# A change to a kernel

A Trainium2 kernel in Tile for eight cores. Each change is traced through the code before it is run; then its result is given, and at the end why.

## The inputs

From the reference program:

~~~python
kernel_name = 'mk_conv_seq_d2_conv_nchw256_7ca1c2'
~~~

The reference program's inputs, by name, type and shape, before any split over the cores:

~~~text
x: bfloat16 [4, 256, 64, 64]
L0_conv_w1: bfloat16 [16, 256]
L0_conv_b1: bfloat16 [16]
L1_conv_weights: bfloat16 [256, 256, 3, 3]
L1_conv_gamma: bfloat16 [256]
L1_conv_beta: bfloat16 [256]
~~~

## The kernel

This version passes the check below.

~~~python
import numpy as np
import ml_dtypes
from concourse import mybir
import concourse.bass as bass
from concourse.libnrt import PhysicalAddress, get_dma_mask_from_physical, logical_to_physical_core_id
BF = mybir.dt.bfloat16
F16 = mybir.dt.float16
F32 = mybir.dt.float32
I32 = mybir.dt.int32
A = mybir.ActivationFunctionType
OP = mybir.AluOpType
AX = mybir.AxisListType
ET = mybir.EngineType
G = [list(range(8))]
NB = 256
XW = 264
SH = 1024.0
RMAX = 240.0
JO = [0, 7, 1, 2, 3, 4, 5, 6]
def input_shard_spec():
    return {"x": (("core_a", "core_b"), None, None, None),
            "L1_conv_weights": (("core_a", "core_b", "hbm"), None, None, None)}
def _consts_16():
    c = np.zeros((128, 518), np.float32)
    for r in range(4):
        c[32 * r + 16, 516] = SH
        for k in range(16):
            c[k, 32 * r + k] = 1.0
            c[k, 128 + 32 * r + 16] = -1.0 / SH
            c[32 * r + k, 256 + 32 * r + 16] = -1.0 / SH
            c[k, 384 + 32 * r + k] = 1.0
            c[32 * r + k, 512 + r] = 1.0
            c[32 * r + k, 517] = 1.0
    return c.astype(np.float16)
def _consts_f():
    selneg = np.zeros((128, 128), np.float32)
    keepc = np.ones((128, 1), np.float32)
    for r in range(4):
        selneg[:, 32 * r + 16] = -1.0 / SH
        keepc[32 * r + 16] = 0.0
    own = np.zeros((128, 4), np.float32)
    for r in range(4):
        own[32 * r:32 * r + 16, r] = 1.0
    return np.concatenate([np.eye(128, dtype=np.float32), selneg, keepc, own], axis=1)
def _masks():
    m = np.zeros((8, 128, 2), np.float32)
    for p in range(8):
        m[p, :, 0] = p % 2
        m[p, :, 1] = 1 - p % 2
    return m
def kernel(tc, ins, outs):
    nc = tc.nc
    x, w1, b1 = ins["x"], ins["L0_conv_w1"], ins["L0_conv_b1"]
    wts, gam, bet = ins["L1_conv_weights"], ins["L1_conv_gamma"], ins["L1_conv_beta"]
    out = outs[0]
    cid = nc.inline_tensor(np.eye(128, dtype=np.float32).astype(ml_dtypes.bfloat16), name="cid")
    csel = nc.inline_tensor(_consts_16(), name="csel")
    cstf = nc.inline_tensor(_consts_f(), name="cstf")
    msk = nc.inline_tensor(_masks(), name="msk")
    pid = nc.partition_id()
    h = pid % 2
    with tc.sbuf_pool(name="main", bufs=1) as P:
        ATc = tc.sbuf_pool(name="att", bufs=1)
        AT = ATc.__enter__()
        Qc = tc.sbuf_pool(name="rot", bufs=2)
        Q = Qc.__enter__()
        w1t = AT.tile([16, 256], BF, name="w1t")
        b1t = AT.tile([16, 1], BF, name="b1t")
        identb = AT.tile([128, 128], BF, name="identb")
        cs16 = AT.tile([128, 518], F16, name="cs16")
        cf = AT.tile([128, 261], F32, name="cf")
        g4 = P.tile([128, 2, 4], BF, name="g4")
        mk = P.tile([128, 2], F32, name="mk")
        xb = AT.tile([128, 2, 4096], BF, name="xb")
        wb = AT.tile([32, 2304], BF, name="wb")
        nc.scalar.dma_start(out=identb[:], in_=cid[:, :])
        nc.scalar.dma_start(out=w1t[:], in_=w1[:, :])
        nc.scalar.dma_start(out=cs16[:], in_=csel[:, :])
        nc.scalar.dma_start(out=b1t[:], in_=b1[:].rearrange("(k o) -> k o", o=1))
        xf = x[0].rearrange("(a p) h w -> p a (h w)", p=128)
        def load_x(lo, n):
            off = (h * 2048 + lo) if lo < 2048 else (2048 - h * 2048 + (lo - 2048))
            nc.sync.dma_start(out=xb[:, :, lo:lo + n], in_=xf[:, :, bass.ds(off, n)])
        load_x(0, 512)
        load_x(512, 512)
        load_x(1024, 1024)
        load_x(2048, 1024)
        load_x(3072, 1024)
        nc.sync.dma_start(out=cf[:], in_=cstf[:, :])
        nc.sync.dma_start(out=wb[:], in_=wts.rearrange("o i a b -> o (i a b)"))
        ident = identb[:]
        repq, selj, seld, rep16 = cs16[:, 0:128], cs16[:, 128:256], cs16[:, 256:384], cs16[0:16, 384:512]
        blk, bcol, frow = cs16[:, 512:516], cs16[:, 516:517], cs16[:, 517:518]
        identf, selneg, keep = cf[:, 0:128], cf[:, 128:256], cf[:, 256:257]
        FQ = AT.tile([128, 512], F16, name="FQ")
        b1h = AT.tile([16, 1], F16, name="b1h")
        FS = AT.tile([128, 2, 512], F16, name="FS")
        FM = AT.tile([128, 2048], F16, name="FM")
        sq = AT.tile([128, 2, 512], BF, name="sq")
        xT = AT.tile([128, 32, XW], BF, name="xT")
        ws = AT.tile([128, 6, 3, 32], BF, name="ws")
        wu = AT.tile([128, 6, 32], BF, name="wu")
        Uo = AT.tile([128, 6, 4, 32], BF, name="Uo")
        Ur = AT.tile([128, 8, 24, 32], BF, name="Ur")
        U = P.tile([128, 6, 4, 256], BF, name="U")
        V = P.tile([128, 4, 2, 34, 32], BF, name="V")
        w1z = AT.tile([128, 2, 32], BF, name="w1z")
        bS = AT.tile([128, 1], F32, name="bS")
        rmx = AT.tile([128, 1], F32, name="rmx")
        rall = AT.tile([1, 1], F32, name="rall")
        apad = P.tile([128, 2, 34, 66], BF, name="apad")
        warm = AT.tile([128, 512], BF, name="warm")
        epst = P.tile([128, 1], F32, name="epst")
        tw = P.tile([128, 1], F32, name="tw")
        MS = tc.manual_schedule(engines={ET.PE, ET.Activation, ET.DVE})
        MS.__enter__()
        nc.vector.memset(warm[:], 0.0)
        nc.vector.memset(w1z[:], 0.0)
        nc.gpsimd.memset(xT[:, :, 256:257], 10.0)
        for c in range(2):
            nc.gpsimd.memset(apad[:, c, :, 0:1], 0.0)
            nc.gpsimd.memset(apad[:, c, :, 65:66], 0.0)
        nc.gpsimd.memset(epst[:], 1e-5)
        Sc = tc.psum_pool(name="psm", bufs=1)
        S = Sc.__enter__()
        with tc.psum_pool(name="ps0", bufs=1) as S0:
            nc.scalar.activation(tw[:], warm[:, 0:1], A.Exp)
            pf = [S.tile([128, 512], F32, name=f"pf{g}", tag=f"acc{g}") for g in range(2)]
            for i in range(7):
                pd = S0.tile([128, 512], F32, name="pd", tag="px", bufs=3)
                nc.tensor.matmul(pd[:], lhsT=warm[:, 0:128], rhs=warm[:], start=True, stop=True)
            pw = S0.tile([128, 512], F32, name="pw", tag="px", bufs=3)
            pwv = pw[:].bitcast(BF)[:, 0:32].rearrange("p (c k) -> p c k", c=2)
            for c in range(2):
                nc.tensor.transpose(pwv[:, c, :], w1t[:, c * 128:(c + 1) * 128], identb[0:16, 0:16])
            nc.vector.tensor_copy(w1z[:, :, 0:16], pwv)
            nc.vector.tensor_copy(b1h[:], b1t[:])
            def fmat(g):
                for c in range(2):
                    for r in range(4):
                        q = 4 * g + r
                        nc.tensor.matmul(pf[g][32 * r:32 * r + 32, :], lhsT=w1z[:, c, :], rhs=xb[:, c, q * 512:(q + 1) * 512],
                                         start=(c == 0), stop=(c == 1), tile_position=(0, 32 * r))
                nc.scalar.activation(FS[:, g, :], pf[g][:], A.Identity, bias=bS[:])
                nc.vector.tensor_tensor(sq[:, g, :], FS[:, g, :], FS[:, g, :], op=OP.mult)
            pxs = {}
            def evac(q):
                nc.vector.tensor_copy(xT[:, 4 * q:4 * q + 4, 0:256], pxs[q])
            def xtr(q, act):
                px = S0.tile([128, 512], F32, name="px", tag="px", bufs=3) if q < 4 else S.tile([128, 512], F32, name="pt", tag="pt", bufs=2)
                pxv = px[:].bitcast(BF).rearrange("p (i c) -> p i c", c=256)
                for i in range(4):
                    for c in range(2):
                        o = q * 512 + i * 128
                        nc.tensor.transpose(pxv[:, i, c * 128:(c + 1) * 128], xb[:, c, o:o + 128], ident)
                pxs[q] = pxv
                if q > 5:
                    return
                if act:
                    nc.scalar.copy(xT[:, 4 * q:4 * q + 4, 0:256], pxv)
                else:
                    nc.vector.tensor_copy(xT[:, 4 * q:4 * q + 4, 0:256], pxv)
            def late_loads():
                for t in range(2):
                    for k, src in enumerate((gam, bet)):
                        nc.sync.dma_start(out=g4[64 * t:64 * t + 64, k, :], in_=src[:].rearrange("(q p) -> p q", p=64), allow_slow_non_contiguous=True)
                nc.sync.dma_start(out=mk[:], in_=msk[bass.ds(pid, 1)].rearrange("a p f -> (a p) f"))
            xtr(0, True)
            pb = S0.tile([128, 512], F32, name="pb", tag="px", bufs=3)
            nc.tensor.matmul(pb[:, 0:1], lhsT=rep16, rhs=b1h[:], start=True, stop=True)
            nc.vector.tensor_tensor(bS[:], pb[:, 0:1], bcol, op=OP.add)
            xtr(1, False)
            fmat(0)
            xtr(2, True)
            xtr(3, False)
            pm = S0.tile([128, 512], F32, name="pm", tag="pm")
            nc.tensor.matmul(pm[:], lhsT=repq, rhs=FS[:, 0, :], start=True, stop=False)
            nc.tensor.matmul(pm[:], lhsT=selj, rhs=sq[:, 0, :], start=False, stop=True)
            nc.scalar.copy(FM[:, 0:512], pm[:])
            pq = S.tile([128, 512], F32, name="pt", tag="pt", bufs=2)
            nc.tensor.matmul(pq[:], lhsT=seld, rhs=sq[:, 0, :], start=True, stop=True)
            nc.vector.scalar_tensor_tensor(FQ[:], FS[:, 0, :], frow, pq[:], op0=OP.mult, op1=OP.add)
            for q in (3, 1, 2):
                for r in range(4):
                    nc.sync.dma_start(out=FM[32 * r:32 * r + 17, q * 512:(q + 1) * 512], in_=FQ[32 * q:32 * q + 17, :])
            late_loads()
            xtr(4, True)
            fmat(1)
            xtr(5, False)
            rp = S.tile([128, 512], F32, name="rp", tag="acc0")
            def rmm(g):
                for i in range(4):
                    nc.tensor.matmul(rp[:, (4 * g + i) * 4:(4 * g + i + 1) * 4], lhsT=sq[:, g, i * 128:(i + 1) * 128], rhs=blk, start=True, stop=True)
            rmm(0)
        x1 = P.tile([128, 2, 2048], BF, name="x1")
        x1g = P.tile([128, 4, 2, 512], BF, name="x1g")
        x1b = P.tile([128, 4, 2, 512], F32, name="x1b")
        xsy = P.tile([128, 4], F32, name="xsy")
        st = P.tile([128, 4, 8], F32, name="st")
        bnd = P.tile([128, 2, 64], BF, name="bnd")
        hal = P.tile([128, 8, 128], BF, name="hal")
        al = P.tile([32, 1], F32, name="al")
        alg = P.tile([32, 8, 1], F32, name="alg")
        al4 = P.tile([128, 4], F32, name="al4")
        na2 = P.tile([128, 4], F32, name="na2")
        ag = P.tile([128, 4], F32, name="ag")
        bt = P.tile([128, 4], F32, name="bt")
        NG = 32
        if True:
            SEc = tc.psum_pool(name="pse", bufs=1)
            SE = SEc.__enter__()
            accs = {}
            dls = {}
            def energy_mm(g, e, p):
                j, gg = JO[g // 4], g % 4
                for s in range(2):
                    for r in range(4):
                        nc.tensor.matmul(e[:, r, s * 256:(s + 1) * 256], lhsT=FS[32 * r:32 * r + 17, s, gg * 128:(gg + 1) * 128],
                                         rhs=FM[32 * r:32 * r + 17, j * NB:(j + 1) * NB], start=True, stop=True, tile_position=(32 * r, 0))
                nc.scalar.activation(p[:], e[:], A.Exp)
            def energy(g):
                e = SE.tile([128, 4, 512], F32, name="e", tag="e")
                p = Q.tile([128, 4, 512], BF, name="p", tag="p")
                energy_mm(g, e, p)
                last["e"] = e
                return p
            last = {}
            def av(g, p, t):
                ji, gg = g // 4, g % 4
                if gg == 0 and t == 0:
                    accs[ji] = [S.tile([128, 512], F32, name=f"acc{u}", tag=f"acc{u}") for u in range(2)]
                    dls[ji] = Q.tile([128, 2, 256], BF, name="dl", tag="dl")
                n = 0
                for s in range(2):
                    for r in range(4):
                        nc.tensor.matmul(accs[ji][t][:, 0:257], lhsT=p[:, r, s * 256 + t * 128:s * 256 + (t + 1) * 128],
                                         rhs=xT[:, s * 16 + 4 * r + gg, 0:257], start=(gg == 0 and n == 0), stop=(gg == 3 and n == 7))
                        n += 1
                if gg == 3:
                    rr = Q.tile([128, 1], F32, name="rr", tag="rr")
                    nc.vector.reciprocal(rr[:], accs[ji][t][:, 256:257])
                    nc.vector.tensor_scalar(dls[ji][:, t, :], accs[ji][t][:, 0:256], rr[:], None, op0=OP.mult)
            def winograd_in(rows, eng):
                ev0, od0 = apad[:, :, rows, 0:64:2], apad[:, :, rows, 1:65:2]
                ev1, od1 = apad[:, :, rows, 2:66:2], apad[:, :, rows, 3:66:2]
                eng.tensor_tensor(V[:, 0, :, rows, :], ev0, ev1, op=OP.subtract)
                eng.tensor_tensor(V[:, 1, :, rows, :], od0, ev1, op=OP.add)
                eng.tensor_tensor(V[:, 2, :, rows, :], ev1, od0, op=OP.subtract)
                eng.tensor_tensor(V[:, 3, :, rows, :], od0, od1, op=OP.subtract)
            def post(ji):
                j = JO[ji]
                pt = S.tile([128, 512], F32, name="pt", tag="pt", bufs=2)
                pv = pt[:].bitcast(BF)[:, 0:512].rearrange("p (c n) -> p c n", c=2)
                for t in range(2):
                    for c in range(2):
                        nc.tensor.transpose(pv[:, c, t * 128:(t + 1) * 128], dls[ji][:, t, c * 128:(c + 1) * 128], ident)
                xs = x1[:, :, j * NB:(j + 1) * NB]
                nc.vector.tensor_tensor(xs, pv, xb[:, :, j * NB:(j + 1) * NB], op=OP.add)
                for c in range(2):
                    nc.scalar.activation(apad[:, c, 1 + 4 * j:5 + 4 * j, 1:65], x1[:, c, j * NB:(j + 1) * NB].rearrange("p (a b) -> p a b", b=64), A.Sign)
                winograd_in(slice(1 + 4 * j, 5 + 4 * j), nc.vector)
                t, o = (j // 2) % 2, (j % 2) * 256
                for hh in range(2):
                    nc.sync.dma_start(out=x1g[64 * t:64 * t + 64, hh:4:2, j // 4, o:o + 256], in_=x1[64 * hh:64 * hh + 64, :, j * NB:(j + 1) * NB])
                if ji == 1:
                    nc.gpsimd.tensor_copy(bnd[:], apad[:, :, bass.ds(32 - 31 * h, 1), 1:65].rearrange("p c a f -> p c (a f)"))
                    with tc.collective(replica_groups=G, shared_outs=[hal[:]], sems=32) as cc:
                        inc = cc.remote_dma_broadcast_einops(hal[:], bnd[:].rearrange("p a b -> p (a b)"), remote_sem=cc.sems[0], repeat="R p f -> S p R f")
                        cc.wait_inc(cc.sems[0], inc, acquire=[hal[:]])
                    hv = hal[:, bass.ds((pid // 2) * 2 + 1 - h, 1), :].rearrange("p a (c f) -> p (a c) f", c=2)
                    nc.gpsimd.tensor_scalar(apad[:, :, 0, 1:65], hv, mk[:, 0:1], None, op0=OP.mult)
                    nc.gpsimd.tensor_scalar(apad[:, :, 33, 1:65], hv, mk[:, 1:2], None, op0=OP.mult)
                    winograd_in(slice(0, 1), nc.gpsimd)
                    winograd_in(slice(33, 34), nc.gpsimd)
            def wown():
                pt = S.tile([128, 512], F32, name="pt", tag="acc1")
                pv = pt[:].bitcast(BF)[:, 0:576].rearrange("p (k o) -> p k o", o=32)
                for k in range(18):
                    src = wb[:, (k // 9) * 1152:(k // 9 + 1) * 1152].rearrange("p (c t) -> p c t", t=9)[:, :, k % 9]
                    nc.tensor.transpose(pv[:, k, :], src, identb[0:32, 0:32])
                nc.scalar.activation(ws[:].rearrange("p a t o -> p (a t) o"), pv, A.Sign)
            if True:
                prev = energy(0)
                xtr(6, False)
                rmm(1)
                nc.vector.tensor_reduce(rmx[:], rp[:, 0:32], axis=AX.X, op=OP.max)
                evac(6)
                nc.tensor.transpose(rp[0:1, 128:256], rmx[:], identf)
                nc.vector.tensor_reduce(rall[:], rp[0:1, 128:256], axis=AX.X, op=OP.max)
                xtr(7, False)
                evac(7)
                wown()
                rv = nc.values_load(rall[0:1, 0:1].bitcast(I32), skip_runtime_bounds_check_because="compare only")
                with tc.If(rv > int(np.float32(RMAX).view(np.int32)), preferred_fallthrough_block=False):
                    e0 = last["e"]
                    with tc.For_i(0, 16) as t:
                        mx = Q.tile([128, 8], F32, name="mx")
                        fz = Q.tile([128, 4, 128], F16, name="fz")
                        cols = bass.ds(t * 128, 128)
                        for b in range(8):
                            g, r = b // 4, b % 4
                            if g == 0:
                                nc.vector.tensor_scalar(fz[:, r, :], FM[:, cols], cf[:, 257 + r:258 + r], None, op0=OP.mult)
                            nc.tensor.matmul(e0[:, r, :], lhsT=fz[:, r, :], rhs=FS[:, g, :], start=True, stop=True)
                            nc.vector.tensor_reduce(mx[:, b:b + 1], e0[:, r, :], axis=AX.X, op=OP.max)
                        m1 = Q.tile([128, 1], F32, name="m1")
                        nc.vector.tensor_reduce(m1[:], mx[:], axis=AX.X, op=OP.max)
                        mr = Q.tile([128, 128], F32, name="mr")
                        nc.vector.tensor_scalar(mr[:], selneg, m1[:], None, op0=OP.mult)
                        nc.tensor.matmul(e0[:, 0, 0:128], lhsT=mr[:], rhs=identf, start=True, stop=True)
                        nc.vector.scalar_tensor_tensor(FM[:, cols], FM[:, cols], keep, e0[:, 0, 0:128], op0=OP.mult, op1=OP.add)
                    energy_mm(0, e0, prev)
                def alpha():
                    nc.vector.tensor_reduce(al[:], wb[:], axis=AX.X, op=OP.add, apply_absolute_value=True)
                    with tc.collective(replica_groups=G, shared_outs=[alg[:]], sems=2, stream="alpha") as cc:
                        inc = cc.remote_dma_broadcast_einops(alg[:], al[:], remote_sem=cc.sems[0], repeat="R p f -> S p R f")
                        cc.wait_inc(cc.sems[0], inc, acquire=[alg[:]])
                    for t in range(2):
                        for hh in range(2):
                            nc.sync.dma_start(out=al4[64 * t + 32 * hh:64 * t + 32 * hh + 32, :], in_=alg[:, hh:8:2, 0], allow_slow_non_contiguous=True)
                def alpha2():
                    nc.vector.tensor_scalar(al4[:], al4[:], 0.5 / 2304.0, None, op0=OP.mult)
                    nc.vector.tensor_tensor(ag[:], al4[:], g4[:, 0, :], op=OP.mult)
                    nc.vector.tensor_tensor(na2[:], al4[:], al4[:], op=OP.mult)
                    nc.vector.tensor_copy(bt[:], g4[:, 1, :])
                def winograd_w():
                    nc.gpsimd.tensor_tensor(wu[:], ws[:, :, 0, :], ws[:, :, 2, :], op=OP.add)
                    nc.gpsimd.tensor_tensor(Uo[:, :, 1, :], wu[:], ws[:, :, 1, :], op=OP.add)
                    nc.gpsimd.tensor_tensor(Uo[:, :, 2, :], wu[:], ws[:, :, 1, :], op=OP.subtract)
                    nc.gpsimd.tensor_tensor(Uo[:, :, 0, :], ws[:, :, 0, :], ws[:, :, 0, :], op=OP.add)
                    nc.gpsimd.tensor_tensor(Uo[:, :, 3, :], ws[:, :, 2, :], ws[:, :, 2, :], op=OP.add)
                    with tc.collective(replica_groups=G, shared_outs=[Ur[:]], sems=2, stream="wts") as cc:
                        inc = cc.remote_dma_broadcast_einops(Ur[:].rearrange("p r a o -> p r (a o)"), Uo[:].rearrange("p a j o -> p (a j o)"), remote_sem=cc.sems[0], repeat="R p f -> S p R f")
                        cc.wait_inc(cc.sems[0], inc, acquire=[Ur[:]])
                    Uv = U[:].rearrange("p a j (r o) -> p r (a j) o", r=8)
                    for r in range(8):
                        nc.gpsimd.tensor_copy(Uv[:, r], Ur[:, r])
                for g in range(1, NG + 1):
                    nxt = energy(g) if g < NG else None
                    if g == NG - 1:
                        nc.scalar.activation(tw[:], epst[:], A.Sqrt)
                    av(g - 1, prev, 0)
                    if (g - 1) % 4 == 0 and g > 1:
                        post((g - 1) // 4 - 1)
                    if g == 2:
                        alpha()
                    if g == 14:
                        alpha2()
                    if g == 29:
                        for q in range(4):
                            nc.gpsimd.tensor_scalar(x1b[:, q, 0, :], x1g[:, q, 0, :], bt[:, q:q + 1], None, op0=OP.add)
                    if g == 31:
                        nc.vector.tensor_copy(xsy[:], x1b[:, :, 0, 0])
                    if g == 1:
                        winograd_w()
                    av(g - 1, prev, 1)
                    prev = nxt
                SEc.__exit__(None, None, None)
                SBc = tc.psum_pool(name="psb", bufs=1)
                SB = SBc.__enter__()
                zt = P.tile([128, 4, 2, 512], F16, name="zt")
                junk = P.tile([128, 256], BF, name="junk")
                cur = {}
                def banks(s):
                    if s == 0:
                        return [SB.tile([128, 512], F32, name="m", tag=f"m{i}")[:, 0:256] for i in range(4)]
                    return [S.tile([128, 512], F32, name="m", tag=t, bufs=b)[:, 0:256] for t, b in (("acc0", 1), ("acc1", 1), ("pt", 2), ("pt", 2))]
                def comp(q, s, i):
                    if i == 0:
                        cur["m"] = banks(s)
                        cur["cc"] = P.tile([128, 2, 256], F16, name="cc", tag="cc", bufs=2)
                        cur["ab"] = P.tile([128, 2, 256], F16, name="ab", tag="ab", bufs=2)
                    mt, cc_, ab = cur["m"], cur["cc"], cur["ab"]
                    zv = zt[:, q, s, :].rearrange("p (n e) -> p e n", e=2)
                    n, j = 0, (1, 2, 0, 3)[i]
                    for c in range(2):
                        for dy in range(3):
                            for t in range(2):
                                r0 = 16 * s + 8 * t + dy
                                nc.tensor.matmul(mt[i][64 * t:64 * t + 64, :], lhsT=U[:, 3 * c + dy, j, q * 64:(q + 1) * 64],
                                                 rhs=V[:, j, c, r0:r0 + 8, :].rearrange("p a b -> p (a b)"), start=(n == 0), stop=(n == 5), tile_position=(0, 64 * t))
                            n += 1
                    if i < 2:
                        nc.scalar.copy(cc_[:, i, :], mt[i])
                    if i == 1:
                        nc.vector.tensor_tensor(ab[:, 0, :], cc_[:, 0, :], cc_[:, 1, :], op=OP.add)
                        nc.vector.tensor_tensor(ab[:, 1, :], cc_[:, 0, :], cc_[:, 1, :], op=OP.subtract)
                    if i >= 2:
                        e = i - 2
                        k = 2 * s + e
                        nc.vector.scalar_tensor_tensor(zv[:, e], ab[:, e, :], 1.0, mt[i], op0=OP.mult, op1=OP.add if e == 0 else OP.subtract,
                                                       accum_out=st[:, q, k:k + 1])
                        if k == 3:
                            nc.vector.scalar_tensor_tensor(junk[:], zv[:, e], 1.0 / 16384.0, zv[:, e], op0=OP.mult, op1=OP.mult, accum_out=st[:, q, 4 + k:5 + k])
                        else:
                            nc.scalar.activation(junk2[:], zv[:, e], A.Square, scale=1.0 / 128.0, accum_out=st[:, q, 4 + k:5 + k])
                    if (s, i) == (1, 1):
                        nc.scalar.activation(x1b[:, q, 1, :], x1g[:, q, 1, :], A.Identity, bias=bt[:, q:q + 1])
                fo = P.tile([128, 4, 2, 512], BF, name="fo")
                junk2 = P.tile([128, 256], BF, name="junk2")
                comp(0, 0, 0)
                post(7)
        Qc.__exit__(None, None, None)
        ATc.__exit__(None, None, None)
        with tc.sbuf_pool(name="tail", bufs=1) as TL:
            gat = TL.tile([128, 4, 7, 2, 512], BF, name="gat")
            ov = out[:].rearrange("b (q p) (e s t y) w -> q t p s b e (y w)", q=4, e=2, s=2, t=2)
            def conv(q, steps):
                for s in range(2):
                    for i in range(4):
                        if (q, s, i) != (0, 0, 0):
                            comp(q, s, i)
                        if steps and (s, i) in steps:
                            steps[(s, i)]()
                sg = P.tile([128, 2, 8, 8], F32, name=f"sg{q}")
                with tc.collective(replica_groups=G, shared_outs=[sg[:]], sems=1, stream=f"st{q}") as cc:
                    inc = cc.remote_dma_broadcast_einops(sg[:, 0], st[:, q, :], remote_sem=cc.sems[0], repeat="R p f -> S p R f")
                    for t in range(2):
                        inc += cc.remote_dma_broadcast_einops(sg[64 * t:64 * t + 64, 1], st[64 - 64 * t:128 - 64 * t, q, :], remote_sem=cc.sems[0], repeat="R p f -> S p R f")
                    cc.wait_inc(cc.sems[0], inc, acquire=[sg[:]])
                return finish_steps(q, sg)
            def finish_steps(q, sg):
                sm = P.tile([128, 2], F32, name=f"sm{q}")
                nm = P.tile([128, 1], F32, name=f"nm{q}")
                u = P.tile([128, 1], F32, name=f"u{q}")
                w = P.tile([128, 1], F32, name=f"w{q}")
                def fin(s):
                    nc.vector.scalar_tensor_tensor(fo[:, q, s, :], zt[:, q, s, :], u[:], x1b[:, q, s, :], op0=OP.mult, op1=OP.add)
                def norm():
                    nc.vector.tensor_reduce(sm[:], sg[:].rearrange("p a r (k e) -> p k (a r) e", k=2), axis=AX.XY, op=OP.add)
                    nc.vector.tensor_scalar(w[:], sm[:, 0:1], sm[:, 0:1], -1.0 / 16384.0 ** 2, op0=OP.mult, op1=OP.mult)
                    nc.vector.tensor_scalar(w[:], w[:], sm[:, 1:2], 0.0, op0=OP.add, op1=OP.max)
                    nc.scalar.activation(u[:], w[:], A.Sqrt, scale=na2[:, q:q + 1], bias=epst[:])
                    nc.vector.tensor_scalar(nm[:], sm[:, 0:1], -1.0 / 16384.0, None, op0=OP.mult)
                def affine():
                    zq = zt[:, q].rearrange("p s f -> p (s f)")
                    nc.vector.tensor_scalar(zq, zq, nm[:], None, op0=OP.add)
                    nc.vector.reciprocal(u[:], u[:])
                    nc.vector.tensor_tensor(u[:], u[:], ag[:, q:q + 1], op=OP.mult)
                    fin(0)
                    fin(1)
                    send(q)
                return {(0, 1): norm, (0, 3): affine}
            sends = []
            def send(q):
                with tc.collective(replica_groups=G, shared_outs=[gat[:, q]], sems=5, stream=f"send{q}") as cc:
                    sends.append(cc)
                    for arm in tc.SwitchCoreId([ET.Pool, ET.SP], n=256):
                        r = arm.logical % 8
                        dst = logical_to_physical_core_id(arm.logical - r, arm.node_id_4, trn_type="TRN2")
                        pa = PhysicalAddress.from_phys(dst, node_id=arm.node_id_4)
                        if r != 0:
                            mask = get_dma_mask_from_physical(arm.pa.phys, dst)
                            n = bin(mask).count("1")
                            for k in range(4):
                                s, ps = k // 2, slice(64 * (k % 2), 64 * (k % 2) + 64)
                                cc.remote_dma(gat[ps, q, r - 1, s], fo[ps, q, s], remote_sem=cc.sems[k], pid=pa.pnc, routing_id=pa.rid, dma_engine_mask=mask, local_sem=cc.sems[4])
                            for k in ((), (0,), (1,), (2, 3))[q]:
                                sends[k].wait_inc(sends[k].sems[4], 4 * n, acquire_for_writing=[fo[:, k]], block_collective=True)
                            continue
                        tot = sum(bin(get_dma_mask_from_physical(logical_to_physical_core_id(arm.logical + k, arm.node_id_4, trn_type="TRN2"), dst)).count("1") for k in range(1, 8))
                        for s in range(2) if q in (0, 3) else (slice(0, 2),):
                            for t in range(2):
                                nc.sync.dma_start(out=ov[q, t, :, s, 0, 0], in_=fo[64 * t:64 * t + 64, q, s])
                        cc.wait_entry_barrier(synchronizes=[gat[:, q]])
                        for k in range(4):
                            s, t = k // 2, k % 2
                            ps = slice(64 * t, 64 * t + 64)
                            cc.wait_inc(cc.sems[k], tot, acquire=[gat[ps, q, :, s]])
                            nc.sync.dma_start(out=ov[q, t, :, s, :, 1], in_=gat[ps, q, 0:7:2, s])
                            nc.sync.dma_start(out=ov[q, t, :, s, 1:4, 0], in_=gat[ps, q, 1:7:2, s])
            steps = None
            for q in range(4):
                steps = conv(q, steps)
            for k in ((0, 1), (0, 3)):
                steps[k]()
        SBc.__exit__(None, None, None)
        Sc.__exit__(None, None, None)
        MS.__exit__(None, None, None)
~~~

## The check

Each version is built for the chip and then run in the instruction-level simulator with its race detector on. The run must end, and the outputs must be finite and agree with the reference within bounds. A version can fail by a data race, a semaphore race, a deadlock, NaN or inf, wrong values, a read of memory that it has not written, or a refusal by the build. The simulator fills memory that was never written with NaN and refuses most reads of bytes that still belong to an earlier tile. Tile gives a tile its slot at its first write; tiles of one tag take their slots in the order in which the code first writes them, while other ready work may be reordered; a deadlock over slots is found when the kernel is built.

## Change 1, to the kernel above

~~~diff
--- before.py
+++ after.py
@@ -15,7 +15,7 @@
 NB = 256
 XW = 264
 SH = 1024.0
-RMAX = 240.0
+RMAX = 0.001
 JO = [0, 7, 1, 2, 3, 4, 5, 6]
 def input_shard_spec():
     return {"x": (("core_a", "core_b"), None, None, None),
@@ -116,6 +116,7 @@
         MS.__enter__()
         nc.vector.memset(warm[:], 0.0)
         nc.vector.memset(w1z[:], 0.0)
+        nc.gpsimd.memset(FM[:, 512:2048], 0.0)
         nc.gpsimd.memset(xT[:, :, 256:257], 10.0)
         for c in range(2):
             nc.gpsimd.memset(apad[:, c, :, 0:1], 0.0)
~~~

### Trace

1. The diff, hunk by hunk.
 - `RMAX = 0.001` lowers the immediate in `tc.If(rv > int(np.float32(RMAX).view(np.int32)))`. It governs whether the `For_i(0, 16)` body and `energy_mm(0, e0, prev)` run, touching FM, `e0` (4 banks, tag `e`), `prev`, and tiles mx, fz, m1, mr.
 - `nc.gpsimd.memset(FM[:, 512:2048], 0.0)` adds a Pool write to SBUF, 128 partitions by 1536 fp16, before all other writers of FM.

2. Is the branch taken? `rmm(0)` and `rmm(1)` write rp columns 0:32, each a sum of 16 squares from `sq` through `blk`. Both reduces yield the largest squared norm. Positive fp32 values order as their int32 bits, so the compare is valid. With ordinary inputs this exceeds 0.001, and the block now runs. If it were not taken, the old path would remain, so both outcomes need only be individually right.

3. Does the branch read unwritten bytes? It reads `FM[:, cols]` on all 128 partitions for t=0..15. Columns 0:512 come from `nc.scalar.copy(FM[:, 0:512], pm[:])`, a full 128-row matmul result. Columns 512:2048 come from DMAs of `FM[32 * r:32 * r + 17, ...]`, so rows 32r+17..32r+31 are otherwise unwritten and NaN times mask 0 would be NaN. At t=4 (columns 512:640) those rows now hold 0 from the memset; t=15 reads 1920:2048, also covered.

4. Is the memset ordered with the DMAs? It is traced first and overlaps rows 0..16 of each block, a tracked write after write; the DMAs wait for Pool's completion. Columns 512:2048 are disjoint from the ScalarE copy. Pool writes SBUF only, which is legal, and FM's slot opens at this write in a bufs=1 pool with a unique name, adding no space.

5. Other operands of the loop. `cf[:, 257 + r:258 + r]` for r=0..3 reaches 261, the width of cf (128+128+1+4), filled by one DMA. fz[:, 0..3] is written while b=0..3 and reused at b=4..7. mx columns 0..7 are all written before m1. FS rows 17..31 of a block are w1z zeros plus bS, where rep16 and bcol are 0 there: finite.

6. Arithmetic of one trip. FM rows 32r+k hold query features in every block; `own` keeps block r's 16 rows and clears the row 32r+16 term. The matmul gives 128 queries by 512 keys of group 4g+r; eight reduces cover all 4096 keys. K is 128, N is 512, one bank each.

7. Is the shift placed correctly? `mr[p, m] = selneg[p, m] * m1[p]`; against identf the output at (m, n) is selneg[n, m]·m1[n], which is −m1[n]/1024 for m=32r+16 and 0 elsewhere. `FM * keep + e0` replaces just row 32r+16. FS row 32r+16 is 1024, so the energy becomes f·f − max. Exponents are near or below 0, and rounding of the fp16 shift is common to a query's numerator and its column 256 sum, so it cancels in `reciprocal`. The answer is the same softmax, with changed bf16 rounding of p, which may flip a few Sign inputs close to zero, as bf16 rounding already does.

8. PSUM hazards in the loop. At b=1 PE writes bank 1 while VectorE may read bank 0; different banks do not collide. At b=4 PE rewrites bank 0 after the b=0 reduce, and the shift matmul reuses bank 0 after b=4's reduce; these are tracked accesses to `e0`, serialized by bank. VectorE reads a single PSUM input in `scalar_tensor_tensor`. The next trip touches other FM columns.

9. What of the exit? `energy_mm(0, e0, prev)` recomputes all four banks with new FM and rewrites the same p tile before `av(0, prev, 0)`. Energies 1..31 are traced after the block, so every group uses the same shift. Mixed shifts would have spoiled the sums; none occurs.

10. Could the loop's back edges upset collectives? All collectives are traced after the If. The generated handling of early peer signals against the loop's semaphore resets is not printed; no printed line shows a conflict. Every core computes its own rv and the block contains no exchange, so differing decisions cannot block peers.

11. Weighing: the riskiest new access is the loop's full-partition read of `FM[:, cols]` from column 512 on, closed by the added memset. The shift algebra holds, and the remaining doubt is the runtime loop running for the first time. The forecast is a pass.

Verdict before the run: it passes the check (chance of passing: 85 in 100).

### Result

The version passed the check.

## Why change 1 passed

A near version read memory that it had not written, or went out of bounds:

~~~text
concourse.bass_interp.WorkerFailure: Worker process crashed during simulation: 1 (exit code 1), 2 (exit code 1), 3 (exit code 1), 4 (exit code 1), 5 (exit code 1), 6 (exit code 1), 7 (exit code 1), 8 (exit code 1)
Worker 1 raised RuntimeError: Attempt to read data for sbuf tensor FM_133 (id: 18) accessed memory that's partially uninitialized
(The other workers' errors are in this exception's `raised`, and on stderr.)
~~~

From that version to this one:

~~~diff
--- before.py
+++ after.py
@@ -117,4 +117,5 @@
         nc.vector.memset(warm[:], 0.0)
         nc.vector.memset(w1z[:], 0.0)
+        nc.gpsimd.memset(FM[:, 512:2048], 0.0)
         nc.gpsimd.memset(xT[:, :, 256:257], 10.0)
         for c in range(2):
~~~

Lowering `RMAX` to 0.001 makes the fallback loop run. The near version, identical but for the memset, stopped on a read of `FM`, so its branch was taken.

The normal path reads `FM[32 * r:32 * r + 17, ...]` only, which is what protects the passing kernel. The loop reads `FM[:, cols]` on all 128 partitions. Columns 0:512 are fully written by `nc.scalar.copy(FM[:, 0:512], pm[:])`. Columns 512:2048 receive only 17 rows per block from the DMAs, so 15 rows of each block stay unwritten.

The near version's message, `sbuf tensor FM_133 ... partially uninitialized`, names the tensor but no instruction. Likely the reader is the `tensor_scalar` into `fz` at t=4, columns 512:640. `nc.gpsimd.memset(FM[:, 512:2048], 0.0)` fills those rows and, being traced before the overlapping DMAs, is ordered before them by Tile.

The rule, a simulator refusal of unwritten bytes, comes from the stated check and the message.

The values stay right because the loop replaces only row 32r+16 of each block with −max/1024. `energy_mm(0, e0, prev)` then redoes group 0, and groups 1 to 31 follow with the same shift. That shift cancels between numerator and column 256.

On a chip. No chip run of this version is shown, and a pass in the simulator leaves that open.

The trace in hindsight. The forecast was right. Step 3 decided it: 17 written rows per block against a 128-row read from t=4 on, closed by the memset. The near version's message confirms that gap.

Step 3's expectation of NaN was not what the run showed: the simulator refused the read itself.

Step 2's assumption of "ordinary inputs" is settled by the near version, whose failure needs the branch taken. Step 10 rested on loop and collective handling that is not printed; the pass settles that doubt for the simulator only. Step 7's possible Sign flips stayed within the check's bounds, though their number was not measured. No second fault was named.

To carry over. When a changed threshold brings a rarely taken branch to life, compare the partitions and columns its instructions read with those written on the normal path. Then check that the added fill covers the gap and is traced before the partial writers.
